# A change to a kernel

A Trainium2 kernel in raw Bass. Each change is traced through the code before it is run; then its result is given, and at the end why.

## The inputs

From the reference program:

~~~python
kernel_name = 'mk_cond_resid_d2_seqx_r2_4dc504'
~~~

The reference program's inputs, by name, type and shape:

~~~text
x: float32 [8, 1024, 512]
itok_B_0_8: int32 [8]
condB_tauraws: float32 [8]
cond_256: float32 [8, 128]
condB_bn2: float32 [8]
cond_1024: float32 [8, 512]
L0_cond_W1: float32 [10, 512, 128]
L0_cond_b1: float32 [10, 128]
L0_cond_W2: float32 [10, 128, 512]
L0_cond_b2: float32 [10, 512]
L0_cond_gamma: float32 [10, 512]
L0_cond_beta: float32 [10, 512]
L1_cond_tau_ctx: float32 []
L1_cond_Wg: float32 [512, 1024]
L1_cond_bg: float32 [512]
L1_cond_Wn1: float32 [128, 512]
L1_cond_bn1: float32 [128]
L1_cond_Wsoma: float32 [512, 512]
L1_cond_bsoma: float32 [512]
L1_cond_Wtemp: float32 [512, 512]
L1_cond_btemp: float32 [512]
L1_cond_Wout: float32 [512, 512]
L1_cond_gamma: float32 [512]
L1_cond_beta: float32 [512]
~~~

## The kernel

This version passes the check below. Parts that the changes do not touch are left out, as marked.

~~~python
import concourse.bass as bass
from concourse import mybir
from contextlib import ExitStack
P = 128
BATCHES, SEQ, C = 8, 1024, 512
A = 128
D = 8
LANGS = 10
TOK = 512
TILES = BATCHES * SEQ // TOK
NB = TOK // P
NC = C // P
L = 32
NI = P // L
NQ = 4
NH = D // NQ
SPANS = TOK // L
LEVELS = 10
EPS = 1e-5
HC = C // 2
PIECES = NB * NH * 2
AT_DBITS = 0
AT_DMASK = AT_DBITS + 5 * L
AT_QBITS = AT_DMASK + L
AT_QMASK = AT_QBITS + 5 * 32
AT_TBITS = AT_QMASK + 32
AT_RBITS = AT_TBITS + 5 * L
AT_IMASK = AT_RBITS + 5
BITS = AT_IMASK + NI
AL_JD, AL_Q, AL_ROW, AL_CTX = 0, 1, 3, 11
ALS = 12
def cond_resid_kernel(nc, x, xc, ids, w1, w2, b1, b2, g0, be0, wg, wn1, wsoma, wtemp, wout, wn2,
                      bg, g1, be1, cols, taus, bn2, blend, eye, bits, out):
    F = mybir.dt.float32
    R = mybir.dt.float32r
    ALU = mybir.AluOpType
    ACT = mybir.ActivationFunctionType
    AX = mybir.AxisListType
    out_tiles = out.rearrange("b (h t) c -> (b h) t c", t=TOK)
    ctx = ExitStack()
    with ctx:
        def sb(name, shape, dt=F):
            return ctx.enter_context(nc.sbuf_tensor(name, shape, dt))
        def bank(name):
            return ctx.enter_context(nc.psum_tensor(name, [P, 512], F))
        def sem(name):
            return ctx.enter_context(nc.semaphore(name))
        Wg = [sb(f"Wg_{p}", [P, 2 * NC, C], R) for p in ("hi", "lo")]
        Wn1 = [sb(f"Wn1_{p}", [P, NC, A], R) for p in ("hi", "lo")]
        Wsoma = [sb(f"Wsoma_{p}", [P, NC, C], R) for p in ("hi", "lo")]
        Wtemp = [sb(f"Wtemp_{p}", [P, NC, C], R) for p in ("hi", "lo")]
        Wout = sb("Wout", [P, NC, C])
# ... lines 53 to 77 left out
        x1 = [sb(f"x1_{n}", [P, NB, C]) for n in range(2)]
        x1T = [sb(f"x1T_{p}", [P, NC, TOK], R) for p in ("hi", "lo")]
        seq = [sb(f"seq_{p}", [P, NC, TOK], R) for p in ("hi", "lo")]
        Arep = sb("Arep", [P, NB * NI, NH, L])
        Bm = sb("Bm", [P, NB, NI, D])
        g = sb("g", [P, 2, C])
        U = sb("U", [P, 4, NI, HC])
# ... lines 85 to 88 left out
        V = [sb(f"V_{n}", [P, C]) for n in range(2)]
        T_sb = [hid, sb("T_sb", [P, C])]
        soma = sb("soma", [P, NC, TOK])
        stats0, stats1 = ([V[n][:, at:at + 6 * NB].rearrange("p (b s) -> p b s", s=6) for n in range(2)]
                          for at in (128, 160))
        mv0 = sb("mv0", [P, NB, 2])
        mv1 = sb("mv1", [P, NB, 2])
        rows4 = sb("rows4", [P, 4, NB])
        rstd0, rstd1, minus_half, ema_last = (rows4[:, n, :] for n in range(4))
        g_dram = nc.dram_tensor("g_spans", [2, L, NI * C], F, kind="Internal").ap()
        x1_dram = nc.dram_tensor("x1_tiles", [2, P, NB * C], F, kind="Internal").ap()
        stage = [soma[:, :, :], res, T_sb[1][:, :].rearrange("p (n m) -> p n m", n=NC)]
        spare = Arep[:, :, :, :].rearrange("p b h t -> p (b h t)")
        con = spare[:, 0:BITS]
# ... lines 103 to 109 left out
        blend_x = ema.rearrange("p n t -> p (n t)")[:, 0:3 * NC * P].rearrange("p (a n c) -> p a n c", a=3, n=NC)
        chan = [bank(f"chan{n}") for n in range(3)]
        tokp = [bank(f"tokp{n}") for n in range(2)]
        Tp = [bank(f"Tp{n}") for n in range(2)]
# ... lines 114 to 122 left out
        x1_stored = sem("x1_stored")
        g_stored = sem("g_stored")
        grep_in = [sem(f"grep_in{n}") for n in range(2)]
        stored = sem("stored")
        names = {"h": 1, "temp": 4, "n1": 1, "soma": 4, "trx": 4, "tt": 4, "out": 4, "y": 4, "wg": 4,
                 "m": 1, "mrep": 1, "S": 2, "Uused": PIECES // 2, "T": 4}
        full = {n: sem(f"{n}_full") for n in names}
        blend_spread = sem("blend_spread")
        split_hi = sem("split_hi")
        h_ready, gate_ready, h1_ready, soma_ready = sem("h_ready"), sem("gate_ready"), sem("h1_ready"), sem("soma_ready")
        msig_ready, sig_ready, x1hi_ready = sem("msig_ready"), sem("sig_ready"), sem("x1hi_ready")
        T_ready, thi_ready, out_copied, emahi_ready = sem("T_ready"), sem("thi_ready"), sem("out_copied"), sem("emahi_ready")
        scaled_ready = sem("scaled_ready")
        setup_exp = sem("setup_exp")
        split_lo = [sem(f"split_lo{n}") for n in range(5)]
        setup_step = sem("setup_step")
        blend_ready = sem("blend_ready")
        tables_ready = sem("tables_ready")
        sg_ready, ln1_step = sem("sg_ready"), sem("ln1_step")
        y_ready, ln0_step, x1_ready = sem("y_ready"), sem("ln0_step"), sem("x1_ready")
        m_pre, m_ready, Bm_ready, mrep_ready, A_ready = sem("m_pre"), sem("m_ready"), sem("Bm_ready"), sem("mrep_ready"), sem("A_ready")
        pre_ready, g_ready, U_ready, V_ready = sem("pre_ready"), sem("g_ready"), sem("U_ready"), sem("V_ready")
        ema_ready, last_kept, emalo_ready = sem("ema_ready"), sem("last_kept"), sem("emalo_ready")
        x1lo_ready, tlo_ready = sem("x1lo_ready"), sem("tlo_ready")
        half_ready = sem("half_ready")
        rstd0_ready, rstd1_ready = sem("rstd0_ready"), sem("rstd1_ready")
        res_ready = sem("res_ready")
        whole_ready, xb2_ready, xbeta_ready, x1b_ready = sem("whole_ready"), sem("xb2_ready"), sem("xbeta_ready"), sem("x1b_ready")
        def upto(per_tile, tile, j):
            return tile * per_tile + (j + 1)
        def run_slots(eng, slot, first=-1):
            pairs = (TILES - 2) // 2
            for k in range(first, 1):
                slot(k, k & 1, False, k >= 0, True, (k - 1) // 2)
            if first < 1:
                with eng.Fori(0, pairs) as r:
                    slot(r * 2 + 1, 1, True, True, True, r)
                    slot(r * 2 + 2, 0, True, True, True, r)
            for k in range(2 * pairs + 1, TILES + 1):
                slot(k, k & 1, True, k < TILES, k + 1 < TILES, (k - 1) // 2)
        chan_order = [("trx", 0, b) for b in range(1, 4)] + [("temp", -1, e) for e in range(4)] \
            + [("soma", 0, e) for e in range(4)] + [("trx", 1, 0)]
        tok_tail = [("n1", 0, 0)] + [("wg", 0, b) for b in range(4)] + [("tt", 0, b) for b in range(4)]
        tok_order = [("h", 1, 0)] + [item for b in range(4) for item in (("out", -1, b), ("y", 1, b))] + tok_tail
        tok_order_first = [("h", 1, 0)] + [("y", 1, b) for b in range(4)] + tok_tail
        read_by = {"h": h_ready, "temp": sg_ready, "n1": h1_ready, "soma": soma_ready, "trx": x1lo_ready,
                   "tt": tlo_ready, "out": out_copied, "y": y_ready, "wg": pre_ready}
        def tok_order_of(k):
            return tok_order_first if isinstance(k, int) and k <= 0 else tok_order
        def bank_of(order, banks, name, j):
            at = [n for n, (s, _, i) in enumerate(order) if (s, i) == (name, j)][0]
            return banks[at % len(banks)]
        def wait_bank(pe, order, banks, k, name, j):
            at = [n for n, (s, _, i) in enumerate(order) if (s, i) == (name, j)][0]
            while True:
                at -= len(banks)
                if at < 0:
                    at += len(order)
                    k = k - 1
                s, ahead, i = order[at]
                tile = k + ahead
                if isinstance(k, int):
                    if k < -1:
                        return
                    if not 0 <= tile < TILES:
                        continue
                pe.wait_ge(read_by[s], upto(names[s], tile, i))
                return
        block = ctx.enter_context(nc.Block())
        @block.sync
        def _(sp):
            def load_language(batch):
                one = sp.value_load(lang[0:1, bass.ds(batch, 1)], min_val=0, max_val=LANGS - 1)
                sp.dma_start(W1[:, :, :], w1[bass.ds(one, 1)].rearrange("a (n p) m -> p (a n) m", p=P)).then_inc(ld_lang, 16)
                sp.dma_start(W2[:, :], w2[bass.ds(one, 1)].rearrange("a p m -> p (a m)")).then_inc(ld_lang, 16)
                sp.dma_start(b1_col[:, :], b1[bass.ds(one, 1)].rearrange("a (p m) -> p (a m)", p=P)).then_inc(ld_lang, 16)
                for row, src in ((b2_row, b2), (gamma0_row, g0), (beta0_row, be0)):
                    sp.dma_start(row[:, :], src[bass.ds(one, 1)].to_broadcast([P, C])).then_inc(ld_lang, 16)
            def load_split(n, src, dst):
                sp.dma_start(dst, src.rearrange("(n p) m -> p n m", p=P)).then_inc(ld_split[n], 16)
            def load_x(tile):
                sp.dma_start(x_t[:, :, :], x[bass.ds(tile, 1)].rearrange("a (n p) c -> p (a n) c", p=P)).then_inc(ld_x, 16)
            def load_xT(tile):
                sp.dma_start(xT[:, :, :], xc[bass.ds(tile, 1)].rearrange("a (n p) t -> p (a n) t", p=P)).then_inc(ld_xT, 16)
# ... lines 207 to 224 left out
            def second_loads():
                sp.wait_ge(full["h"], 1)
                load_xT(1)
                sp.wait_ge(split_lo[1], 1)
                load_split(3, wg[C:2 * C], stage[0])
                sp.wait_ge(x1_ready, NB)
                load_x(1)
                sp.wait_ge(split_lo[2], 1)
                load_split(4, wtemp, stage[1])
                sp.dma_start(Wout[:, :, :], wout.rearrange("(n p) m -> p n m", p=P)).then_inc(ld_wout, 16)
                sp.dma_start(x1_dram[0], x1[0][:, :, :].rearrange("p b c -> p (b c)")).then_inc(x1_stored, 16)
            def slot(k, odd, has_prev, has_cur, has_next, r):
                if not has_prev:
                    second_loads()
                elif has_next:
                    if odd:
                        load_language(r + 1)
                    sp.wait_ge(U_ready, upto(PIECES, k - 1, 3 * PIECES // 4 - 1))
                    load_x(k + 1)
                    sp.wait_ge(U_ready, upto(PIECES, k - 1, PIECES - 1))
                    load_xT(k + 1)
                if has_prev:
                    if has_next:
                        sp.wait_ge(full["h"], upto(1, k + 1, 0))
                    else:
                        sp.wait_ge(U_ready, upto(PIECES, k - 1, PIECES - 1))
                    sp.dma_start(x1_back[:, :, :].rearrange("p b c -> p (b c)"), x1_dram[odd ^ 1]).then_inc(ld_back, 16)
                def store_result():
                    for b in range(NB):
                        sp.wait_ge(res_ready, upto(4, k - 1, b))
                        sp.dma_start(out_tiles[bass.ds(k - 1, 1), b * P:(b + 1) * P, :].rearrange("a p c -> p (a c)"),
                                     res[:, b, :]).then_inc(stored, 16)
                if not has_cur:
                    store_result()
                if has_cur:
                    for b in range(NB):
                        sp.wait_ge(g_ready, upto(4, k, b))
                        sp.dma_start(g_dram[b % 2].rearrange("s (i c) -> i s c", i=NI), g[:, b % 2, :]).then_inc(g_stored, 16)
                        if b == 1 and has_prev:
                            store_result()
                        sp.wait_ge(g_stored, 16 * upto(4, k, b))
                        sp.dma_start(grep[b % 2][:, :, :].rearrange("p i c -> p (i c)"),
                                     g_dram[b % 2].unsqueeze(0).to_broadcast([NQ, L, NI * C])).then_inc(grep_in[b % 2], 16)
                if has_next:
                    sp.wait_ge(x1_stored, 16 * upto(1, k, 0))
                    sp.dma_start(x1_dram[odd ^ 1], x1[odd ^ 1][:, :, :].rearrange("p b c -> p (b c)")).then_inc(x1_stored, 16)
            first_loads()
            run_slots(sp, slot, first=0)
            sp.wait_ge(stored, 16 * NB * TILES)
            sp.wait_ge(x1_stored, 16 * TILES)
        @block.gpsimd
        def _(pool):
            nc.gpsimd.memset(minus_half, -0.5).then_inc(half_ready, 1)
            pool.wait_ge(half_ready, 1)
            def slot(k, odd, has_prev, has_cur, has_next, r):
                if has_cur:
                    for n in range(NC):
                        if n == 0:
                            if has_prev:
                                pool.wait_ge(full["Uused"], upto(PIECES // 2, k - 1, PIECES // 2 - 1))
                            pool.wait_ge(x1lo_ready, upto(4, k, NB - 1))
                        if n == 0 and not has_prev:
                            pool.wait_ge(blend_spread, 1)
                        nc.gpsimd.tensor_tensor(ema[:, n, :], x1T[0][:, n, :].bitcast(F), x1T[1][:, n, :].bitcast(F),
                                                ALU.add).then_inc(whole_ready, 1)
                if has_next:
                    pool.wait_ge(ld_x, 16 * upto(1, k + 1, 0))
                    if odd:
                        pool.wait_ge(ld_lang, 96 * (r + 2))
                    for b in range(NB):
                        if has_prev:
                            pool.wait_ge(g_ready, upto(4, k - 1, b))
                            if b == 0:
                                pool.wait_ge(x1_stored, 16 * upto(1, k - 1, 0))
                        nc.gpsimd.tensor_tensor(x1[odd ^ 1][:, b, :], x_t[:, b, :], b2_row[:, :], ALU.add).then_inc(xb2_ready, 1)
                    for b in range(NB):
                        pool.wait_ge(xb2_ready, upto(4, k + 1, b))
                        nc.gpsimd.tensor_tensor(x_t[:, b, :], x_t[:, b, :], beta0_row[:, :], ALU.add).then_inc(xbeta_ready, 1)
                if has_prev:
                    pool.wait_ge(ld_back, 16 * upto(1, k - 1, 0))
                    if isinstance(k, int):
                        pool.wait_ge(ld_rows, 16 * 4)
                    for b in range(NB):
                        nc.gpsimd.tensor_tensor(x1_back[:, b, :], x1_back[:, b, :], beta1_row[:, :], ALU.add).then_inc(x1b_ready, 1)
                    pool.wait_ge(ln1_step, upto(13, k - 1, 8))
                    nc.gpsimd.tensor_tensor(rstd1, rstd1, minus_half, ALU.pow).then_inc(rstd1_ready, 1)
                if has_next:
                    pool.wait_ge(ln0_step, upto(13, k + 1, 8))
                    nc.gpsimd.tensor_tensor(rstd0, rstd0, minus_half, ALU.pow).then_inc(rstd0_ready, 1)
                    if not has_cur:
                        pool.wait_ge(split_hi, 2)
                        nc.gpsimd.tensor_tensor(Wsoma[1][:, :, :], stage[0], Wsoma[0][:, :, :].bitcast(F),
                                                ALU.subtract).then_inc(split_lo[1], 1)
                if has_prev:
                    for b in range(NB):
                        pool.wait_ge(scaled_ready, upto(4, k - 1, b))
                        pool.wait_ge(x1b_ready, upto(4, k - 1, b))
                        nc.gpsimd.tensor_tensor(res[:, b, :], res[:, b, :], x1_back[:, b, :], ALU.add).then_inc(res_ready, 1)
            run_slots(pool, slot)
        @block.scalar
        def _(act):
            def split(n, stage_n, dst):
                act.wait_ge(ld_split[n], 16)
                nc.scalar.activation(dst, stage[stage_n], ACT.Identity).then_inc(split_hi, 1)
            def slot(k, odd, has_prev, has_cur, has_next, r):
                def high(name, tile, b, ps, dst, ready):
                    act.wait_ge(full[name], upto(4, tile, b))
                    nc.scalar.activation(dst[0][:, :, b * P:(b + 1) * P],
                                         ps[:, :].rearrange("p (n t) -> p n t", n=NC),
                                         ACT.Identity).then_inc(ready, 1)
                def soma_gelu(e):
                    act.wait_ge(full["soma"], upto(4, k, e))
                    nc.scalar.activation(soma[:, e, :], bank_of(chan_order, chan, "soma", e)[:, :], ACT.Gelu,
                                         bias=col[:, 1 + e:2 + e]).then_inc(soma_ready, 1)
                def x1_high(tile, b):
                    high("trx", tile, b, bank_of(chan_order, chan, "trx", b), x1T, x1hi_ready)
                def trace_high(b):
                    high("tt", k, b, bank_of(tok_order, tokp, "tt", b), seq, thi_ready)
                if has_cur:
                    for b in range(1, NB):
                        x1_high(k, b)
                for e in range(NC):
                    if has_prev:
                        ps = bank_of(chan_order, chan, "temp", e)
                        act.wait_ge(full["temp"], upto(4, k - 1, e))
                        nc.scalar.activation(ps[:, :], ps[:, :], ACT.Sigmoid, bias=col[:, 5 + e:6 + e]).then_inc(gate_ready, 1)
                if has_next:
                    act.wait_ge(full["h"], upto(1, k + 1, 0))
                    nc.scalar.activation(hid[:, :], bank_of(tok_order_of(k), tokp, "h", 0)[:, :], ACT.Relu,
                                         bias=b1_col[:, :]).then_inc(h_ready, 1)
                if has_cur:
                    for n in range(NC):
                        act.wait_ge(ema_ready, upto(4, k, n))
                        nc.scalar.activation(seq[0][:, n, :], ema[:, n, :], ACT.Identity).then_inc(emahi_ready, 1)
                if has_prev:
                    for b in range(NB):
                        act.wait_ge(full["out"], upto(4, k - 1, b))
                        nc.scalar.activation(res[:, b, :], bank_of(tok_order_of(k), tokp, "out", b)[:, :],
                                             ACT.Identity).then_inc(out_copied, 1)
                if has_cur:
                    if not has_prev:
                        split(3, 0, Wg[0][:, NC:2 * NC, :])
                    act.wait_ge(full["n1"], upto(1, k, 0))
                    nc.scalar.activation(hid[:, :], bank_of(tok_order_of(k), tokp, "n1", 0)[:, :], ACT.Gelu,
                                         bias=col[:, 0:1]).then_inc(h1_ready, 1)
                    if not has_prev:
                        act.wait_ge(split_lo[3], 1)
                    soma_gelu(0)
                    act.wait_ge(m_pre, upto(1, k, 0))
                    nc.scalar.activation(m_nat, m_nat, ACT.Sigmoid).then_inc(msig_ready, 1)
                if has_prev:
                    act.wait_ge(rstd1_ready, upto(1, k - 1, 0))
                    for b in range(NB):
                        act.wait_ge(ln1_step, upto(13, k - 1, 9 + b))
                        nc.scalar.activation(res[:, b, :], res[:, b, :], ACT.Identity, scale=rstd1[:, b:b + 1]).then_inc(scaled_ready, 1)
                def open_gate(b):
                    act.wait_ge(pre_ready, upto(4, k, b))
                    nc.scalar.activation(g[:, b % 2, :], g[:, b % 2, :], ACT.Sigmoid).then_inc(sig_ready, 1)
                def trace(b):
                    act.wait_ge(full["T"], upto(4, k, b))
                    nc.scalar.activation(T_sb[b % 2][:, :], Tp[b % 2][:, :], ACT.Identity).then_inc(T_ready, 1)
                if has_cur:
                    for b in range(3):
                        open_gate(b)
                        if b == 0 and not has_prev:
                            split(4, 1, Wtemp[0][:, :, :])
                    trace(0)
                    open_gate(3)
                    soma_gelu(1)
                    trace(1)
                    soma_gelu(2)
                    trace_high(0)
                    trace(2)
                    trace_high(1)
                    soma_gelu(3)
                    trace(3)
                    trace_high(2)
                if has_next:
                    if not has_cur:
                        split(0, 2, Wn1[0][:, :, :])
                        split(1, 0, Wsoma[0][:, :, :])
                        split(2, 1, Wg[0][:, 0:NC, :])
                    x1_high(k + 1, 0)
                if has_cur:
                    trace_high(3)
            act.wait_ge(ld_small, 96)
            nc.scalar.activation(alpha[:, 0, :], alpha[:, 0, :], ACT.Exp).then_inc(setup_exp, 1)
            act.wait_ge(blend_ready, 1)
            nc.scalar.activation(blend_c, blend_c, ACT.Exp).then_inc(setup_exp, 1)
            act.wait_ge(blend_spread, 1)
            for hh in range(NH):
                nc.scalar.activation(w_qs[:, hh, :], Tp[hh][:, :], ACT.Identity)
            nc.scalar.activation(w_jd[:, :], smp[:, :], ACT.Identity).then_inc(setup_exp, 1)
            run_slots(act, slot)
        @block.vector
        def _(dve):
            steps = [0]
            def link(ins):
                steps[0] += 1
                ins.then_inc(setup_step, 1)
                dve.wait_ge(setup_step, steps[0])
            V_ = nc.vector
            def split(n, stage_n, dst):
                dve.wait_ge(split_hi, n + 1)
                V_.tensor_tensor(dst[1], stage[stage_n], dst[0].bitcast(F), ALU.subtract).then_inc(split_lo[n], 1)
            def small_tables():
                dve.wait_ge(ld_small, 96)
                link(V_.tensor_reduce(blend_s, blend_c, AX.X, ALU.max))
                V_.tensor_tensor(blend_c, blend_c, blend_s.unsqueeze(2).to_broadcast([P, NC, D]), ALU.subtract).then_inc(blend_ready, 1)
                dve.wait_ge(setup_exp, 1)
                link(V_.tensor_scalar(alpha[:, 0, :], alpha[:, 0, :], 1.0, None, ALU.add))
                link(V_.reciprocal(alpha[:, 0, :], alpha[:, 0, :]))
                V_.tensor_copy(alpha_ctx[:, :], alpha[:, 0, AL_CTX:AL_CTX + 1])
                dve.wait_ge(setup_exp, 2)
                link(V_.tensor_reduce(blend_s, blend_c, AX.X, ALU.add))
                link(V_.reciprocal(blend_s, blend_s))
                link(V_.tensor_tensor(blend_c, blend_c, blend_s.unsqueeze(2).to_broadcast([P, NC, D]), ALU.mult))
                for hh in range(NH):
                    for n in range(NC):
                        V_.tensor_copy(blend_x[:, hh, n, :].rearrange("p (q s) -> p q s", q=NQ),
                                       blend_c[:, n, hh * NQ:(hh + 1) * NQ].unsqueeze(2).to_broadcast([P, NQ, L]))
                for n in range(NC):
                    last = V_.tensor_copy(blend_x[:, 2, n, :].rearrange("p (j d) -> p j d", d=D),
                                          blend_c[:, n, :].unsqueeze(1).to_broadcast([P, SPANS, D]))
                last.then_inc(blend_ready, 1)
            def decay_tables():
                def bits_at(at, width):
                    return con[:, at:at + 5 * width].rearrange("p (n t) -> p n t", n=5)
                for n in range(1, LEVELS):
                    link(V_.tensor_tensor(alpha[:, n, :], alpha[:, n - 1, :], alpha[:, n - 1, :], ALU.mult))
                link(V_.tensor_scalar(alpha_1, alpha, 1.0, None, ALU.subtract))
                V_.tensor_tensor(factors[:, :, 0, :], bits_at(AT_TBITS, L),
                                 alpha_1[:, 0:5, AL_JD].unsqueeze(2).to_broadcast([P, 5, L]), ALU.mult)
                V_.tensor_tensor(factors[:, :, 1:3, :], bits_at(AT_DBITS, L).unsqueeze(2).to_broadcast([P, 5, NH, L]),
                                 alpha_1[:, 0:5, AL_Q:AL_Q + NH].unsqueeze(3).to_broadcast([P, 5, NH, L]), ALU.mult)
                V_.tensor_tensor(factors[:, :, 3, :], bits_at(AT_QBITS, 32),
                                 alpha_1[:, 5:10, AL_JD].unsqueeze(2).to_broadcast([P, 5, 32]), ALU.mult)
                link(V_.tensor_tensor(factors_s, alpha_1[:, 0:5, AL_ROW:AL_ROW + D],
                                      con[:, AT_RBITS:AT_RBITS + 5].unsqueeze(2).to_broadcast([P, 5, D]), ALU.mult))
                power, power_s = factors[:, 0, :, :], factors_s[:, 0, :]
                V_.tensor_scalar(power, power, 1.0, None, ALU.add)
                link(V_.tensor_scalar(power_s, power_s, 1.0, None, ALU.add))
                for n in range(1, 5):
                    V_.scalar_tensor_tensor(power, factors[:, n, :, :], 1.0, power, ALU.add, ALU.mult)
                    link(V_.scalar_tensor_tensor(power_s, factors_s[:, n, :], 1.0, power_s, ALU.add, ALU.mult))
                V_.tensor_tensor(Dpow[:, :, :], power[:, 1:3, :],
                                 con[:, AT_DMASK:AT_DMASK + L].unsqueeze(1).to_broadcast([P, NH, L]), ALU.mult)
                V_.tensor_tensor(Qpow, power[:, 3, :], con[:, AT_QMASK:AT_QMASK + 32], ALU.mult)
                link(V_.tensor_scalar(Tpow, power[:, 0, :], alpha[:, 0, AL_JD:AL_JD + 1], None, ALU.mult))
                V_.tensor_tensor(Epow[:, :, :].rearrange("p x (i t) -> p (x i) t", t=L), Qpow.unsqueeze(2).to_broadcast([P, 32, L]),
                                 Tpow.unsqueeze(1).to_broadcast([P, 32, L]), ALU.mult)
                V_.tensor_tensor(Rpow[:, :, :], power_s.unsqueeze(1).to_broadcast([P, NI, D]),
                                 con[:, AT_IMASK:AT_IMASK + NI].unsqueeze(2).to_broadcast([P, NI, D]),
                                 ALU.mult).then_inc(tables_ready, 1)
                dve.wait_ge(tables_ready, 1)
            def slot(k, odd, has_prev, has_cur, has_next, r):
                new = x1[odd ^ 1]
                def low(tile, b, ps, dst, hi_ready, ready):
                    dve.wait_ge(hi_ready, upto(4, tile, b))
                    at = slice(b * P, (b + 1) * P)
                    V_.tensor_tensor(dst[1][:, :, at], ps[:, :].rearrange("p (n t) -> p n t", n=NC),
                                     dst[0][:, :, at].bitcast(F), ALU.subtract).then_inc(ready, 1)
                def context(n):
                    if odd and n == 0:
                        dve.wait_ge(last_kept, upto(1, k - 1, 0))
                    dve.wait_ge(whole_ready, upto(4, k, n))
                    V_.tensor_tensor_scan(ema[:, n, :], alpha_ctx[:, 0:1].to_broadcast([P, TOK]), ema[:, n, :],
                                          ema_last[:, n:n + 1] if odd else 0.0, ALU.mult, ALU.add).then_inc(ema_ready, 1)
                def x1_low(tile, b):
                    low(tile, b, bank_of(chan_order, chan, "trx", b), x1T, x1hi_ready, x1lo_ready)
                def trace_low(b):
                    low(k, b, bank_of(tok_order, tokp, "tt", b), seq, thi_ready, tlo_ready)
                if has_cur:
                    for b in range(1, NB):
                        x1_low(k, b)
                if has_cur and not has_prev:
                    split(0, 2, [w[:, :, :] for w in Wn1])
                    split(2, 1, [w[:, 0:NC, :] for w in Wg])
                for e in range(NC):
                    if has_prev:
                        dve.wait_ge(gate_ready, upto(4, k - 1, e))
                        V_.tensor_tensor(soma[:, e, :], bank_of(chan_order, chan, "temp", e)[:, :], soma[:, e, :],
                                         ALU.mult).then_inc(sg_ready, 1)
                    if has_cur and e:
                        context(e - 1)
                if has_cur:
                    context(NC - 1)
                    for n in range(NC):
# ... lines 513 to 515 left out
                def input_statistics(b):
                    dve.wait_ge(y_ready, upto(4, k + 1, b))
                    V_.bn_stats(stats0[odd][:, b, :], new[:, b, :]).then_inc(ln0_step, 1)
                for b in range(NB):
# ... lines 520 to 522 left out
                    if has_next:
                        dve.wait_ge(full["y"], upto(4, k + 1, b))
                        dve.wait_ge(xb2_ready, upto(4, k + 1, b))
                        V_.tensor_tensor(new[:, b, :], bank_of(tok_order_of(k), tokp, "y", b)[:, :], new[:, b, :],
                                         ALU.add).then_inc(y_ready, 1)
                        if b:
# ... lines 529 to 531 left out
                if has_next:
                    input_statistics(NB - 1)
                if has_cur and not has_prev:
                    split(3, 0, [w[:, NC:2 * NC, :] for w in Wg])
                if has_prev:
# ... lines 537 to 547 left out
                if has_next:
# ... lines 549 to 553 left out
                    V_.tensor_scalar(rstd0, mv0[:, :, 1], EPS, None, ALU.add).then_inc(ln0_step, 1)
                if has_cur:
                    dve.wait_ge(full["m"], upto(1, k, 0))
                    V_.tensor_tensor(m_nat, smp[:, 0:NB * D].rearrange("p (b d) -> p b d", b=NB),
                                     bn2_row[:, :].unsqueeze(1).to_broadcast([P, NB, D]), ALU.add).then_inc(m_pre, 1)
# ... lines 559 to 562 left out
                def input_normed():
                    dve.wait_ge(rstd0_ready, upto(1, k + 1, 0))
                    for b in range(NB):
                        dve.wait_ge(ln0_step, upto(13, k + 1, 9 + b))
                        dve.wait_ge(xbeta_ready, upto(4, k + 1, b))
                        V_.scalar_tensor_tensor(new[:, b, :], new[:, b, :], rstd0[:, b:b + 1], x_t[:, b, :],
                                                ALU.mult, ALU.add).then_inc(x1_ready, 1)
                if has_cur:
                    dve.wait_ge(msig_ready, upto(1, k, 0))
                    V_.tensor_scalar(m_nat, m_nat, 0.5, None, ALU.add).then_inc(m_ready, 1)
                if has_next:
                    input_normed()
                if has_cur:
                    dve.wait_ge(m_ready, upto(1, k, 0))
                    V_.tensor_tensor(Bm[:, :, :, :], m_nat.unsqueeze(2).to_broadcast([P, NB, NI, D]),
                                     Rpow[:, :, :].unsqueeze(1).to_broadcast([P, NB, NI, D]), ALU.mult).then_inc(Bm_ready, 1)
                    def products(b, hh):
                        for c in range(2):
                            n = 4 * b + 2 * hh + c
                            if b == 0 and hh == 0 and c == 0:
                                dve.wait_ge(A_ready, upto(1, k, 0))
                            if hh == 0 and c == 0:
                                dve.wait_ge(grep_in[b % 2], 16 * upto(2, k, b // 2))
                            if c == 0 and b == 0:
                                if has_prev and hh == 1:
                                    dve.wait_ge(stored, 16 * upto(4, k - 1, NB - 1))
                            elif c == 0:
                                dve.wait_ge(full["Uused"], upto(PIECES // 2, k, n // 2 - 2))
                            at = slice(c * HC, (c + 1) * HC)
                            V_.tensor_tensor(U[:, (n + 2) % 4, :, :], grep[b % 2][:, :, at],
                                             w_qs[:, hh, at].unsqueeze(1).to_broadcast([P, NI, HC]), ALU.mult).then_inc(U_ready, 1)
                    def gate_logits(b):
                        dve.wait_ge(full["wg"], upto(4, k, b))
                        if b == 2:
                            dve.wait_ge(full["S"], upto(2, k, 0))
                        V_.tensor_tensor(g[:, b % 2, :], bank_of(tok_order_of(k), tokp, "wg", b)[:, :], bg_row[:, :],
                                         ALU.add).then_inc(pre_ready, 1)
                    def gated(b):
                        dve.wait_ge(sig_ready, upto(4, k, b))
                        V_.tensor_tensor(g[:, b % 2, :], g[:, b % 2, :], x1[odd][:, b, :], ALU.mult).then_inc(g_ready, 1)
                    def span_states(half):
                        rows = slice(half * 64, half * 64 + 64)
                        dve.wait_ge(full["S"], upto(2, k, half))
                        V_.tensor_tensor(V[odd][rows, :], smp[rows, :], w_jd[rows, :], ALU.mult).then_inc(V_ready, 1)
                    if not has_prev:
                        dve.wait_ge(ld_rows, 16 * 4)
                    gate_logits(0)
                    dve.wait_ge(full["mrep"], upto(1, k, 0))
                    V_.tensor_copy(m_rep.rearrange("p (b i) h -> p b i h", b=NB),
                                   smp[:, 32:32 + NI * NB * NH].rearrange("p (i b h) -> p b i h", i=NI, b=NB)).then_inc(mrep_ready, 1)
                    gated(0)
                    if not has_prev:
                        split(4, 1, [w[:, :, :] for w in Wtemp])
                        dve.wait_ge(setup_exp, 3)
                    dve.wait_ge(mrep_ready, upto(1, k, 0))
                    V_.tensor_tensor(Arep[:, :, :, :],
                                     m_rep.unsqueeze(3).to_broadcast([P, NB * NI, NH, L]),
                                     Dpow[:, :, :].unsqueeze(1).to_broadcast([P, NB * NI, NH, L]),
                                     ALU.mult).then_inc(A_ready, 1)
                    gate_logits(1)
                    gated(1)
                    products(0, 0)
                    span_states(0)
                    gate_logits(2)
                    products(0, 1)
                    gated(2)
                    products(1, 0)
                    products(1, 1)
                    gate_logits(3)
                    gated(3)
                    products(2, 0)
                    span_states(1)
                    products(2, 1)
                    trace_low(0)
                    products(3, 0)
                    trace_low(1)
                    products(3, 1)
                    trace_low(2)
                if has_next:
                    x1_low(k + 1, 0)
                if has_cur:
                    trace_low(3)
            small_tables()
            decay_tables()
            run_slots(dve, slot)
        @block.tensor
        def _(pe):
            def product(dst, lhsT, rhs, steps, signal):
                for n in range(steps):
                    last = nc.tensor.matmul(dst, lhsT(n), rhs(n), start=(n == 0), stop=(n == steps - 1))
                last.then_inc(full[signal], 1)
            def split_product(dst, lhsT, rhs, steps, first=True, final=True):
                for n in range(steps):
                    for m, (a, b) in enumerate(((0, 0), (0, 1), (1, 0))):
                        last = nc.tensor.matmul(dst, lhsT(a, n), rhs(b, n), start=(first and n == 0 and m == 0),
                                                stop=(final and n == steps - 1 and m == 2))
                return last
            def slot(k, odd, has_prev, has_cur, has_next, r):
                def chan_bank(name, j):
                    wait_bank(pe, chan_order, chan, k, name, j)
                    return bank_of(chan_order, chan, name, j)
                def tok_bank(name, j):
                    wait_bank(pe, tok_order_of(k), tokp, k, name, j)
                    return bank_of(tok_order_of(k), tokp, name, j)
                def x1_by_channels(tile, new, b):
                    ps = chan_bank("trx", b)
                    pe.wait_ge(x1_ready, upto(4, tile, b))
                    for n in range(NC):
                        last = nc.tensor.transpose(ps[:, n * P:(n + 1) * P], new[:, b, n * P:(n + 1) * P], ident[:, :])
                    last.then_inc(full["trx"], 1)
                def temporal_gate(e):
                    ps = chan_bank("temp", e)
                    if e == 0:
                        pe.wait_ge(tlo_ready, upto(4, k - 1, NB - 1))
                        if isinstance(k, int):
                            pe.wait_ge(split_lo[4], 1)
                    at = slice(e * P, (e + 1) * P)
                    split_product(ps[:, :], lambda a, n: Wtemp[a][:, n, at], lambda a, n: seq[a][:, n, :],
                                  NC).then_inc(full["temp"], 1)
                def soma_of(e):
                    ps = chan_bank("soma", e)
                    at = slice(e * P, (e + 1) * P)
                    split_product(ps[:, :], lambda a, n: Wsoma[a][:, n, at], lambda a, n: x1T[a][:, n, :],
                                  NC).then_inc(full["soma"], 1)
                if has_cur:
                    for b in range(1, NB):
                        x1_by_channels(k, x1[odd], b)
                for e in range(NC):
                    if has_prev:
                        temporal_gate(e)
                if has_next:
                    pe.wait_ge(ld_xT, 16 * upto(1, k + 1, 0))
                    if odd:
                        pe.wait_ge(ld_lang, 96 * (r + 2))
                    ps = tok_bank("h", 0)
                    product(ps[:, :], lambda n: W1[:, n, :], lambda n: xT[:, n, :], NC, "h")
                for b in range(NB):
                    if has_prev:
                        if b == 0:
                            pe.wait_ge(sg_ready, upto(4, k - 1, NC - 1))
                            if isinstance(k, int):
                                pe.wait_ge(ld_wout, 16)
                        ps = tok_bank("out", b)
                        product(ps[:, :], lambda n: soma[:, n, b * P:(b + 1) * P], lambda n: Wout[:, n, :], NC, "out")
                    if has_next:
                        if b == 0:
                            pe.wait_ge(h_ready, upto(1, k + 1, 0))
                        ps = tok_bank("y", b)
                        product(ps[:, :], lambda n: hid[:, b * P:(b + 1) * P], lambda n: W2[:, :], 1, "y")
                if has_cur:
                    ps = tok_bank("n1", 0)
                    pe.wait_ge(x1lo_ready, upto(4, k, NB - 1))
                    if not has_prev:
                        pe.wait_ge(split_lo[0], 1)
                    split_product(ps[:, :], lambda a, n: Wn1[a][:, n, :], lambda a, n: x1T[a][:, n, :], NC).then_inc(full["n1"], 1)
                    if not has_prev:
                        pe.wait_ge(split_lo[1], 1)
                    soma_of(0)
                    pe.wait_ge(h1_ready, upto(1, k, 0))
                    if has_prev:
                        pe.wait_ge(V_ready, upto(2, k - 1, 1))
                    else:
                        pe.wait_ge(setup_exp, 3)
                        pe.wait_ge(ld_rows, 16 * 4)
                    for b in range(NB):
                        last = nc.tensor.matmul(smp[:, b * D:(b + 1) * D], hid[:, b * P:(b + 1) * P], Wn2[:, :],
                                                start=True, stop=True)
                    last.then_inc(full["m"], 1)
                    if not has_prev:
                        pe.wait_ge(split_lo[2], 1)
                        pe.wait_ge(split_lo[3], 1)
                    pe.wait_ge(emalo_ready, upto(4, k, NC - 1))
                def value_gate(b, part):
                    ps = tok_bank("wg", b) if part == 0 else bank_of(tok_order_of(k), tokp, "wg", b)
                    src, at = (x1T, seq)[part], slice(b * P, (b + 1) * P)
                    last = split_product(ps[:, :], lambda a, n: src[a][:, n, at], lambda a, n: Wg[a][:, part * NC + n, :],
                                         NC, first=part == 0, final=part == 1)
                    if part:
                        last.then_inc(full["wg"], 1)
                def spread_modulation():
                    pe.wait_ge(m_ready, upto(1, k, 0))
                    for i in range(NI):
                        for q in range(NQ):
                            last = nc.tensor.matmul(smp[q * L:(q + 1) * L, 32 + 8 * i:40 + 8 * i], ident[:, i * L:(i + 1) * L],
                                                    U[:, 3, NI - 1, q:NB * D:NQ], start=True, stop=True)
                    last.then_inc(full["mrep"], 1)
                def span_states(half):
                    pe.wait_ge(g_ready, upto(4, k, 2 * half + 1))
                    if half == 0:
                        pe.wait_ge(Bm_ready, upto(1, k, 0))
                        pe.wait_ge(mrep_ready, upto(1, k, 0))
                    for b in (2 * half, 2 * half + 1):
                        last = nc.tensor.matmul(smp[b * 32:(b + 1) * 32, :], Bm[:, b, :, :].rearrange("p i d -> p (i d)"),
                                                g[:, b % 2, :], start=True, stop=True)
                    last.then_inc(full["S"], 1)
                def within_spans(b, hh):
                    if b == 0 and hh == 0:
                        pe.wait_ge(A_ready, upto(1, k, 0))
                    if hh == 0:
                        if b >= 2 or has_prev:
                            pe.wait_ge(T_ready, upto(4, k, b - 2))
                        elif b == 0:
                            pe.wait_ge(setup_exp, 3)
                    for c in range(2):
                        n = 4 * b + 2 * hh + c
                        pe.wait_ge(U_ready, upto(PIECES, k, n))
                        at = slice(c * HC, (c + 1) * HC)
                        for i in range(NI):
                            last = nc.tensor.matmul(Tp[b % 2][i * L:(i + 1) * L, at], Arep[:, b * NI + i, hh, :],
                                                    U[:, (n + 2) % 4, i, :], start=(hh == 0 and c == 0), stop=False)
                    last.then_inc(full["Uused"], 1)
                def from_before(b):
                    if b == 0 and not has_prev:
                        pe.wait_ge(tables_ready, 1)
                    pe.wait_ge(V_ready, upto(2, k, b // 2))
                    rows = slice(0, 64 * (b // 2 + 1))
                    if odd:
                        nc.tensor.matmul(Tp[b % 2][:, :], Epow[:, NB + b, :], V[0][:, :], start=False, stop=False)
                    nc.tensor.matmul(Tp[b % 2][:, :], Epow[rows, b, :], V[odd][rows, :],
                                     start=False, stop=True).then_inc(full["T"], 1)
                def trace_by_channels(b):
                    ps = tok_bank("tt", b)
                    pe.wait_ge(T_ready, upto(4, k, b))
                    for n in range(NC):
                        last = nc.tensor.transpose(ps[:, n * P:(n + 1) * P], T_sb[b % 2][:, n * P:(n + 1) * P], ident[:, :])
                    last.then_inc(full["tt"], 1)
                if has_cur:
                    value_gate(0, 0)
                    value_gate(0, 1)
                    spread_modulation()
                    value_gate(1, 0)
                    value_gate(1, 1)
                    value_gate(2, 0)
                    span_states(0)
                    value_gate(2, 1)
                    within_spans(0, 0)
                    value_gate(3, 0)
                    within_spans(0, 1)
                    from_before(0)
                    value_gate(3, 1)
                    within_spans(1, 0)
                    soma_of(1)
                    within_spans(1, 1)
                    from_before(1)
                    span_states(1)
                    soma_of(2)
                    within_spans(2, 0)
                    trace_by_channels(0)
                    within_spans(2, 1)
                    from_before(2)
                    trace_by_channels(1)
                    within_spans(3, 0)
                    soma_of(3)
                    within_spans(3, 1)
                    from_before(3)
                    trace_by_channels(2)
                if has_next:
                    x1_by_channels(k + 1, x1[odd ^ 1], 0)
                if has_cur:
                    trace_by_channels(3)
            pe.wait_ge(ld_small, 96)
            pe.wait_ge(blend_ready, 2)
            for n in range(NC):
                at = slice(n * P, (n + 1) * P)
                for hh in range(NH):
                    nc.tensor.transpose(Tp[hh][:, at], blend_x[:, hh, n, :], ident[:, :])
                last = nc.tensor.transpose(smp[:, at], blend_x[:, 2, n, :], ident[:, :])
            last.then_inc(blend_spread, 1)
            run_slots(pe, slot)
def shape_constants():
    import numpy as np
    r = np.arange(P)
    con = np.zeros((P, BITS), np.float32)
    t = np.arange(32)
    def bits(at, n):
        n = np.clip(n, 0, 31)
        for k in range(5):
            con[:, at + 32 * k:at + 32 * (k + 1)] = (n >> k) & 1
    d = t[None, :] - (r % L)[:, None]
    bits(AT_DBITS, d)
    con[:, AT_DMASK:AT_DMASK + L] = d >= 0
    n = t[None, :] - (r // D)[:, None] - 1
    bits(AT_QBITS, n)
    con[:, AT_QMASK:AT_QMASK + 32] = n >= 0
    bits(AT_TBITS, np.broadcast_to(t[None, :], (P, 32)))
    for k in range(5):
        con[:, AT_RBITS + k] = ((L - 1 - r % L) >> k) & 1
    con[:, AT_IMASK:AT_IMASK + NI] = (r // L)[:, None] == np.arange(NI)[None, :]
    return con
def kernel(x, itok_B_0_8, condB_tauraws, cond_256, condB_bn2, cond_1024, L0_cond_W1, L0_cond_b1, L0_cond_W2,
           L0_cond_b2, L0_cond_gamma, L0_cond_beta, L1_cond_tau_ctx, L1_cond_Wg, L1_cond_bg, L1_cond_Wn1,
           L1_cond_bn1, L1_cond_Wsoma, L1_cond_bsoma, L1_cond_Wtemp, L1_cond_btemp, L1_cond_Wout,
           L1_cond_gamma, L1_cond_beta):
    import numpy as np
    import concourse.bacc as bacc
    from concourse.bass_utils import run_bass_kernel_spmd
    c = np.ascontiguousarray
    x = np.asarray(x)
    xs = x.reshape(TILES, TOK, C)
    taus = np.asarray(condB_tauraws)
    rows = np.arange(P)
    tau_table = np.concatenate([taus[rows % D][:, None], taus[rows // L][:, None], taus[NQ + rows // L][:, None],
                                np.broadcast_to(taus[None, :], (P, D)),
                                np.broadcast_to(np.asarray(L1_cond_tau_ctx).reshape(1, 1), (P, 1))], axis=1)
    by_chunk = lambda v: np.asarray(v).reshape(NC, P).T
    cols = np.concatenate([np.asarray(L1_cond_bn1)[:, None], by_chunk(L1_cond_bsoma), by_chunk(L1_cond_btemp)], axis=1)
    arrays = {
# ... lines 870 to 881 left out
    args = {n: nc.dram_tensor(f"in_{n}", a.shape, mybir.dt.from_np(a.dtype), kind="ExternalInput").ap()
            for n, a in arrays.items()}
    out = nc.dram_tensor("out", (BATCHES, SEQ, C), mybir.dt.float32, kind="ExternalOutput").ap()
# ... lines 885 to 888 left out
~~~

## The check

Each version is built for the chip and then run in the instruction-level simulator with its race detector on. The run must end, and the outputs must be finite and agree with the reference within bounds. A version can fail by a data race, a semaphore race, a deadlock, NaN or inf, wrong values, a read of memory that it has not written, or a refusal by the build. The simulator fills memory that was never written with NaN and refuses most reads of bytes that still belong to an earlier tile.

## Change 1, to the kernel above

~~~diff
--- before.py
+++ after.py
@@ -396,17 +396,16 @@
                     trace_high(0)
                     trace(2)
                     trace_high(1)
-                    soma_gelu(3)
                     trace(3)
                     trace_high(2)
+                    soma_gelu(3)
+                    trace_high(3)
                 if has_next:
                     if not has_cur:
                         split(0, 2, Wn1[0][:, :, :])
                         split(1, 0, Wsoma[0][:, :, :])
                         split(2, 1, Wg[0][:, 0:NC, :])
                     x1_high(k + 1, 0)
-                if has_cur:
-                    trace_high(3)
             act.wait_ge(ld_small, 96)
             nc.scalar.activation(alpha[:, 0, :], alpha[:, 0, :], ACT.Exp).then_inc(setup_exp, 1)
             act.wait_ge(blend_ready, 1)
@@ -638,10 +637,9 @@
                     trace_low(1)
                     products(3, 1)
                     trace_low(2)
+                    trace_low(3)
                 if has_next:
                     x1_low(k + 1, 0)
-                if has_cur:
-                    trace_low(3)
             small_tables()
             decay_tables()
             run_slots(dve, slot)
@@ -679,11 +677,14 @@
                     at = slice(e * P, (e + 1) * P)
                     split_product(ps[:, :], lambda a, n: Wtemp[a][:, n, at], lambda a, n: seq[a][:, n, :],
                                   NC).then_inc(full["temp"], 1)
-                def soma_of(e):
-                    ps = chan_bank("soma", e)
+                def soma_of(e, chunks=(0, NC)):
+                    ps = chan_bank("soma", e) if chunks[0] == 0 else bank_of(chan_order, chan, "soma", e)
                     at = slice(e * P, (e + 1) * P)
-                    split_product(ps[:, :], lambda a, n: Wsoma[a][:, n, at], lambda a, n: x1T[a][:, n, :],
-                                  NC).then_inc(full["soma"], 1)
+                    last = split_product(ps[:, :], lambda a, n: Wsoma[a][:, chunks[0] + n, at],
+                                         lambda a, n: x1T[a][:, chunks[0] + n, :], chunks[1] - chunks[0],
+                                         first=chunks[0] == 0, final=chunks[1] == NC)
+                    if chunks[1] == NC:
+                        last.then_inc(full["soma"], 1)
                 if has_cur:
                     for b in range(1, NB):
                         x1_by_channels(k, x1[odd], b)
@@ -812,14 +813,14 @@
                     from_before(2)
                     trace_by_channels(1)
                     within_spans(3, 0)
-                    soma_of(3)
+                    soma_of(3, (0, NC // 2))
                     within_spans(3, 1)
                     from_before(3)
                     trace_by_channels(2)
+                    soma_of(3, (NC // 2, NC))
+                    trace_by_channels(3)
                 if has_next:
                     x1_by_channels(k + 1, x1[odd ^ 1], 0)
-                if has_cur:
-                    trace_by_channels(3)
             pe.wait_ge(ld_small, 96)
             pe.wait_ge(blend_ready, 2)
             for n in range(NC):
~~~

### Trace

1. The hunks in order.
 - ACT tail: `soma_gelu(3)` moves from before `trace(3)` to after `trace_high(2)`, and `trace_high(3)` now precedes `x1_high(k + 1, 0)`. Touches `soma`, `seq[0]`, `x1T[0]`, `soma_ready`, `thi_ready`, `x1hi_ready`.
 - DVE tail: `trace_low(3)` now precedes `x1_low(k + 1, 0)`. Touches `seq[1]`, `x1T[1]`, `tlo_ready`, `x1lo_ready`.
 - PE `soma_of` gains `chunks`: the bank wait happens only when `chunks[0] == 0`, the `full["soma"]` increment only when `chunks[1] == NC`.
 - PE tail: `soma_of(3)` is cut into chunks 0..1 and 2..3, the second after `trace_by_channels(2)`. `trace_by_channels(3)` now precedes the next tile's `x1_by_channels`.

2. Banks of `chan_order` (12 entries, 3 banks): trx1,2,3 at 0,1,2; temp0..3 at 3..6; soma0..3 at 7..10; next trx0 at 11. So soma3 is in `chan[10 % 3]` = chan1, soma0 (7) is also chan1, soma1 (8) and next trx0 (11) are chan2, soma2 is chan0. Order within this list is unchanged: soma3 still starts and ends before trx0.

3. Do both halves add up to one product? First call: steps = 2, `first` True, `final` False, so start is on chunk 0, m = 0, with no stop. Second call: `chunks[0] + n` gives 2, 3; `first` False, so no start; stop at n = 1, m = 2. That is 12 matmuls with one start, as with NC = 4 in one call. Calls with the default (0, 4) give start, stop and the increment as before. `full["soma"]` still climbs by four per tile: k = 0 ends at 4, k = 7 at 32, k = 15 at 64.

4. Can anything between the halves clear the open group's bits? In between come `within_spans(3, 1)` and `from_before(3)`, which write `Tp[1]`, and `trace_by_channels(2)`, which writes tokp0. The Trainium skill's PSUM page limits the clearing to the written 2 KiB bank and its quadrants. None of these is chan1, so the partial sum stays and the second half adds to it.

5. Does the second half need a bank wait? The first half waits `soma_ready` for entry 7, soma0: 4k + 1. After that, chan1's only reader is `soma_gelu(3)`, which waits `full["soma"]` at `upto(4, k, 3)` = 4k + 4, given by the last matmul of the second half. Neither ACT nor DVE touches chan1 while the group is open. The earlier readers of chan1 (temp1, or trx2 at k = 0) were covered by soma0's own bank wait. Closed by `if chunks[1] == NC`.

6. The operands of the late half are `x1T[:, 2..3, :]`. Can tile k + 1 overwrite columns 0..127 too soon? `x1_high(k + 1, 0)` waits `full["trx"]` at `upto(4, k + 1, 0)`: for k = 0, 5, and counts 2, 3, 4 come from that slot's own trx1..3, so 5 comes from `x1_by_channels(1, ..., 0)`. PE issues that after the second half, and matmuls complete in program order. `x1_low` waits `x1hi_ready` behind it. Both writes are ordered after the reads.

7. Tokens: with 18 entries (14 for k <= 0) and 2 banks, tt0..3 lie in tokp0, 1, 0, 1 under either list, since 14 and 10 are both even. `trace_by_channels(3)` waits for tt1: `tlo_ready` at 4k + 2. `trace_low(1)` precedes `products(3, 1)` on DVE, and this is untouched. It also waits `T_ready` at 4k + 4, from `trace(3)`.

8. Is there a cycle? Walk the tail at k = 0.
 - PE issues soma3 first half (soma_ready >= 1, met early), `within_spans(3, 1)` (U_ready 15, 16), `from_before(3)` (V_ready 2, full T becomes 4), and `trace_by_channels(2)` (tlo_ready >= 1, T_ready >= 3, full tt becomes 3). It then issues the second half with no wait (full soma 4), and tt3 (tlo >= 2, T_ready >= 4).
 - ACT: `trace_high(1)` needs full tt 2; `trace(3)` needs full T 4; `trace_high(2)` needs full tt 3; `soma_gelu(3)` needs full soma 4; `trace_high(3)` needs full tt 4. Every increment comes from a PE instruction whose waits are met by earlier ACT steps. In particular T_ready 4 now comes before the gelu, so tt3 on PE does not wait for the gelu.
 - DVE: `products(3, 1)` for n = 14, 15 waits Uused at `n // 2 - 2`, that is `upto(8, 0, 5)` = 6, from `within_spans(2, 1)`. Then `trace_low(2)`, `trace_low(3)` (thi_ready 4), `x1_low(1, 0)` (x1hi_ready 5).
 - trx0 of the next tile needs soma_ready 2 and x1_ready 5; the latter came from `input_normed` early in the slot.
 No cycle for k = 0. The values scale with k for a middle trip such as k = 7. At k = 15 `has_next` is False and the tail ends with tt3.

9. `T_sb` reuse: may `trace(3)`, now without `soma_gelu(3)` in front, overwrite `T_sb[1]` while PE transposes tile block 1? `trace_high(1)` still sits before it and waits `full["tt"]` 4k + 2, which is the last transpose reading `T_sb[1]`. For `T_sb[0]`, which is `hid`, the next Relu waits its own slot's `full["h"]`, issued after `trace_by_channels(2)`.

10. The late `soma_gelu(3)`: does anything use `soma[:, 3, :]` or its bank before it? In slot k + 1 DVE multiplies `soma[:, 3, :]` after `gate_ready` for e = 3, whose sigmoid follows the gelu in ACT's strict FIFO. PE's trx2 (entry 1) wraps to entry 10 and waits soma_ready 4k + 4. trx1 wraps to soma2, 4k + 3. The gelu's overwrite of the old `soma` values follows the out products of tile k - 1, which PE issued before any soma3 matmul. Staging through `stage[0]` is finished before `soma_gelu(0)` by the `split_lo[3]` wait.

11. Moved trace 3: `seq[:, :, 384:512]` was last read by `value_gate(3, 1)`, before tt3 on PE. The next reader, `temporal_gate(0)`, waits `tlo_ready` at 4k + 4, now met one DVE instruction earlier. In the next slot `h` waits tt2 and `out0` (entry 1 to 17) waits tt3; both lists are unchanged.

12. Next trx0 in chan2: readers of soma1 are done by soma_ready 4k + 2. Its reads are chan2 by ACT after `full["trx"]`, then DVE after `x1hi_ready`. trx3 of slot k + 1 (entry 2 to 11) waits x1lo_ready 4(k + 1) + 1, which `x1_low(k + 1, 0)` gives. At k = -1 no `has_cur` part runs, so the three splits and `x1_high(0, 0)` keep their order.

13. Did a removed neighbour carry a wait for something else? Formerly `x1_high(k + 1, 0)` preceded `trace_high(3)`. Pool's `ema` of the next slot waits x1lo_ready for NB - 1, a later event. SP waits none of the moved counters. Buffer declarations in lines 53 to 77, 85 to 88 and 103 to 109 are left out, so aliases there cannot be read. The printed alias names `stage[0]` for `soma` and `hid` for `T_sb[0]` are handled in steps 9 and 10.

14. Weighing: no step left a fault. The riskiest new access is the second half of soma3, which adds into chan1 without a bank wait and reads `x1T` late. It is closed by the increment sitting only on the final half and by `x1_by_channels(k + 1, ...)` being issued after it. The forecast is a pass.

Verdict before the run: it passes the check (chance of passing: 94 in 100).

### Result

The version passed the check.

## Why change 1 passed

A near version failed with a data race:

~~~text
RaceCondition: Single-core race (core 0)
WRITE(x1T_hi) without proper synchronization with prior op READ(x1T_hi) which is PE instruction #309, but this WRITE is only synchronized with PE instructions through #302.
Prior Instruction I-2349 :  PE Matmult out=[dt.float32@chan2_set:[[512, 128], [1, 512]]] in=[dt.float32r@x1T_hi_set+1024:[[2048, 128], [1, 512]], dt.float32r@Wsoma_lo_set+1408:[[2048, 128], [1, 128]]] start_tensor_calc=False stop_tensor_calc=False tile_size=(128, 128) tile_position=(0, 0) 
[cut]
~~~

From that version to this one:

~~~diff
--- before.py
+++ after.py
@@ -162,5 +162,5 @@
                 slot(k, k & 1, True, k < TILES, k + 1 < TILES, (k - 1) // 2)
         chan_order = [("trx", 0, b) for b in range(1, 4)] + [("temp", -1, e) for e in range(4)] \
-            + [("soma", 0, e) for e in range(3)] + [("trx", 1, 0), ("soma", 0, 3)]
+            + [("soma", 0, e) for e in range(4)] + [("trx", 1, 0)]
         tok_tail = [("n1", 0, 0)] + [("wg", 0, b) for b in range(4)] + [("tt", 0, b) for b in range(4)]
         tok_order = [("h", 1, 0)] + [item for b in range(4) for item in (("out", -1, b), ("y", 1, b))] + tok_tail
@@ -399,4 +399,6 @@
                     trace(3)
                     trace_high(2)
+                    soma_gelu(3)
+                    trace_high(3)
                 if has_next:
                     if not has_cur:
@@ -405,7 +407,4 @@
                         split(2, 1, Wg[0][:, 0:NC, :])
                     x1_high(k + 1, 0)
-                if has_cur:
-                    trace_high(3)
-                    soma_gelu(3)
             act.wait_ge(ld_small, 96)
             nc.scalar.activation(alpha[:, 0, :], alpha[:, 0, :], ACT.Exp).then_inc(setup_exp, 1)
@@ -639,8 +638,7 @@
                     products(3, 1)
                     trace_low(2)
+                    trace_low(3)
                 if has_next:
                     x1_low(k + 1, 0)
-                if has_cur:
-                    trace_low(3)
             small_tables()
             decay_tables()
@@ -820,9 +818,8 @@
                     from_before(3)
                     trace_by_channels(2)
+                    soma_of(3, (NC // 2, NC))
+                    trace_by_channels(3)
                 if has_next:
                     x1_by_channels(k + 1, x1[odd ^ 1], 0)
-                if has_cur:
-                    trace_by_channels(3)
-                    soma_of(3, (NC // 2, NC))
             pe.wait_ge(ld_small, 96)
             pe.wait_ge(blend_ready, 2)
~~~

The split delays the last reads of `x1T`. The second half of `soma_of(3)` reads chunks 2 and 3 over all 512 tokens, while `x1_high(k + 1, 0)` rewrites columns 0 to 127 of every chunk. That write waits for `full["trx"]` at `upto(4, k + 1, 0)`, raised by the last transpose of `x1_by_channels(k + 1, x1[odd ^ 1], 0)`. The passing version issues the half before those transposes, so the increment covers it. The Trainium skill's TensorE page says matmuls complete in program order. `x1_low` follows through `x1hi_ready`.

The near version issued `soma_of(3, (NC // 2, NC))` after the transposes and `trace_by_channels(3)`. Its message names the pair's read: `x1T_hi_set+1024` is chunk 2, `Wsoma_lo_set+1408` is 2·512 + 384 (chunk 2, e = 3), and `chan2` is entry 11 of its `chan_order`. The write was ordered only through #302. Four transposes and three matmuls later is #309, the chunk 2, m = 2 matmul, so #302 is likely the signalling transpose. The writer is not printed; `x1_high(k + 1, 0)` is the likely one.

The deciding rule, from code and message: an increment covers only PE work issued up to it.

The trace in hindsight. Step 6 decided it: `full["trx"]` is raised after the late half, and both `x1T` writes wait behind it. Steps 3 to 5 rightly close the open group in chan1. Two false statements, both harmless, stand in step 8. The first is "for n = 14, 15 waits Uused": the code has `elif c == 0`, so only n = 14 waits; the value 6 is right. The second is that the PE waits are met by earlier ACT steps: U_ready, V_ready and tlo_ready are raised by DVE, as the PE list in the same step implies, and they too are raised without waiting for the moved gelu. The pass settles, for the simulator, the cycle question of step 8 and the buffer aliases that step 13 could not read in the left-out declarations. It does not settle a chip run (not run).

To carry over. When part of a PE product is moved later, find the next writer of its operand and check that the PE instruction whose increment that writer waits for is still issued after the moved reads.
